# A change to a kernel

A Trainium2 kernel in raw Bass. Each change is traced through the code before it is run; then its result is given, and at the end why.

## The inputs

From the reference program:

~~~python
kernel_name = 'mk_vit_tower_cls_d1_tok_img768_r4_f1ec3d'
~~~

The reference program's inputs, by name, type and shape:

~~~text
x: float32 [64, 3, 96, 96]
cls_tok: float32 [1, 1, 192]
L0_tok_W: float32 [192, 768]
L0_tok_b: float32 [192]
L0_attn_qkv_w: float32 [576, 192]
L0_attn_qkv_b: float32 [576]
L0_attn_ln_g: float32 [192]
L0_attn_ln_b: float32 [192]
L0_ffn_f_know: float32 [128, 192, 128]
L0_ffn_r_know: float32 [128, 128, 192]
L0_ffn_W_fk: float32 [192, 64]
L0_ffn_b_fk: float32 [64]
L0_ffn_W_rk: float32 [192, 64]
L0_ffn_b_rk: float32 [64]
L0_ffn_emb_fk: float32 [128, 64]
L0_ffn_emb_rk: float32 [128, 64]
~~~

## The kernel

This version passes the check below. Parts that the changes do not touch are left out, as marked.

~~~python
import numpy as np
import concourse.bass as bass
from concourse import mybir
from contextlib import ExitStack
F32 = mybir.dt.float32
BF16 = mybir.dt.bfloat16
I32 = mybir.dt.int32
U32 = mybir.dt.uint32
ALU = mybir.AluOpType
ACT = mybir.ActivationFunctionType
AX = mybir.AxisListType
BATCH, CH, IMG, PATCH = 64, 3, 96, 16
HP = IMG // PATCH
TOK = HP * HP + 1
D = 192
DH = D // 2
# ... lines 17 to 19 left out
HALVES = 2
# ... lines 21 to 23 left out
G_IMG = 8
# ... lines 25 to 28 left out
SUB = G_IMG // 2 * CH * HP
LINE = PATCH * IMG
VG = 3
VGROUPS = HEADS // VG
VW = HD + 1
EXPERTS, RANK, DS, TOPK = 128, 128, 64, 4
TOKENS = BATCH * TOK
ROWS = 128
TTILES = -(-TOKENS // ROWS)
PTOK = TTILES * ROWS
LAST = TOKENS - (TTILES - 1) * ROWS
# ... lines 40 to 57 stand in the diff
FREED = EXPERTS // 2
EARLY = FREED * 256 // (CHUNK * D)
def tiles_of(g):
    return list(range(READY[g - 1], READY[g])) if g >= 1 else []
def ring_order():
    uses = [("pixels", 0, u) for u in range(4)]
    uses += [("project", 0, n) for n in range(2)] + [("pixels", 1, u) for u in range(4)]
    for g in range(GROUPS + 1):
        if g + 1 < GROUPS:
            uses += [("project", g + 1, n) for n in range(2)]
        uses += [("turned", t, 0) for t in tiles_of(g)]
        if g + 2 < GROUPS:
# ... lines 70 to 76 stand in the diff
def tower(nc, x, cls_tok, tok_w, tok_b, qkv_w, qkv_b, ln_g, ln_b,
          f_know, r_know, w_fk, b_fk, w_rk, b_rk, emb_fk, emb_rk, out):
    ctx = ExitStack()
    with ctx:
        phase = [ctx]
        def sb(name, shape, dt=F32):
            return phase[0].enter_context(nc.sbuf_tensor(name, shape, dt))
        def sem(name):
            return ctx.enter_context(nc.semaphore(name))
        bank = [ctx.enter_context(nc.psum_tensor(f"bank{i}", [128, 512], F32)) for i in range(8)]
        h2_dram = nc.dram_tensor("h2_dram", [PTOK, D], F32, kind="Internal").ap()
        wide_dram = [nc.dram_tensor(f"wide_dram{b}", [SLOTS, D], F32, kind="Internal").ap() for b in range(2)]
        mid_dram = [nc.dram_tensor(f"mid_dram{b}", [SLOTS, RANK], F32, kind="Internal").ap() for b in range(2)]
        ident = sb("ident", [128, 128])
        ones = sb("ones", [128, 128])
        before = sb("before", [128, 128], BF16)
        after = sb("after", [128, 128], BF16)
        upto = sb("upto", [128, 128], BF16)
        ones_bf = sb("ones_bf", [128, 1], BF16)
        iota_n = sb("iota_n", [128, EXPERTS])
        iota_blk = sb("iota_blk", [128, BLOCKS])
        r_mat = sb("r_mat", [DH + 1, 2, 2 * EXPERTS])
# ... lines 99 to 105 left out
        idxf = sb("idxf", [ROWS, TTILES, 2, TOPK])
        wts = sb("wts", [ROWS, TTILES, 2, TOPK])
        slots = sb("slots", [ROWS, TTILES, 2 * TOPK], I32)
        owner = sb("owner", [1, 2, 2, BLOCKS], I32)
        step_has = sb("step_has", [1, 2, STEPS])
        steps_f = sb("steps_f", [1, 2])
        half_has = sb("half_has", [1, STEPS])
        half_f = sb("half_f", [1, 1])
        half_used = sb("half_used", [1, 1], I32)
        steps_used = sb("steps_used", [1, 2, 2], I32)
# ... lines 116 to 121 stand in the diff
        tmp_col = sb("tmp_col", [128, 1])
        phase[0] = ExitStack()
# ... lines 124 to 136 left out
        embT = sb("embT", [DS, 2, EXPERTS])
# ... lines 138 to 140 left out
        phase[0].close()
        phase[0] = ctx
        x2b = sb("x2b", [ROWS, SPREAD, D])
        rank = []
        phase[0] = ExitStack()
# ... lines 146 to 152 stand in the diff
        phase[0] = ExitStack()
        rank.append(sb("rank1", [ROWS, BATCHES[1][1] - BATCHES[1][0], 2 * EXPERTS]))
        phase[0].close()
        phase[0] = ExitStack()
        gat = [sb(f"gat{i}", [ROWS, TOPK, D]) for i in range(2)]
        acc = [sb(f"acc{i}", [ROWS, 2, D]) for i in range(2)]
        comb = [sb(f"comb{i}", [ROWS, RANK]) for i in range(2)]
        phase[0].close()
        phase[0] = ctx
        rank_room = sb("rank_room", [ROWS, 10, 2 * EXPERTS])
        phase[0] = ExitStack()
        x2t = [sb(f"x2t{i}", [ROWS, D]) for i in range(3)]
        x2T = [sb(f"x2T{i}", [DH + 1, 2, ROWS]) for i in range(3)]
        logit = [sb(f"logit{i}", [ROWS, 2, EXPERTS]) for i in range(3)]
        escr = sb("escr", [ROWS, 2, EXPERTS])
        hot = [sb(f"hot{i}", [ROWS, 2, TOPK, EXPERTS], BF16) for i in range(3)]
# ... lines 169 to 175 stand in the diff
        rt = sb("rt", [128, TILES + 3])
        top8 = [sb(f"top8_{i}", [ROWS, 2, 8]) for i in range(3)]
        idx8 = [sb(f"idx8_{i}", [ROWS, 2, 8], U32) for i in range(3)]
        nmax = [sb(f"nmax{i}", [ROWS, 2]) for i in range(3)]
        etop = sb("etop", [ROWS, 3, 2, TOPK])
# ... lines 181 to 184 left out
        phase[0] = ExitStack()
        diag = sb("diag", [128, 2, 128])
        phase[0].close()
        phase[0] = ctx
        pick = sb("pick", [ROWS, 2 * TOPK, EXPERTS])
        cnt_i = sb("cnt_i", [128, 2], I32)
        nblk_i = sb("nblk_i", [128, 2], I32)
        nblk = sb("nblk", [128, 2], BF16)
        cum = sb("cum", [128, 2])
# ... lines 194 to 199 stand in the diff
        lines = [sb(f"lines{s}", [SUB, LINE]) for s in range(2)]
        patches = [sb(f"patches{s}", [SUB, HALVES, HP, 128]) for s in range(2)]
# ... lines 202 to 209 stand in the diff
        xnT = sb("xnT", [DH, 2, G_IMG, TOK])
        xnT_rep = sb("xnT_rep", [DH, 2 * G_IMG, VG, TOK])
# ... lines 212 to 231 left out
        phase[0].close()
        phase[0] = ExitStack()
        matrices = sb("matrices", [128, EXPERTS * 256])
        phase[0].close()
        phase[0] = ctx
# ... lines 237 to 240 left out
        weights_ready = sem("weights_ready")
        cleared = sem("cleared")
# ... lines 243 to 249 stand in the diff
        dve_step = sem("dve_step")
        embn_ready = sem("embn_ready")
# ... lines 252 to 268 left out
        slot_step = sem("slot_step")
# ... lines 270 to 292 left out
        idx_done = sem("idx_done")
# ... lines 294 to 301 left out
        hot_ready = sem("hot_ready")
# ... lines 303 to 306 left out
        plan_ev = [sem(f"plan_ev{b}") for b in range(2)]
        slot_ready = sem("slot_ready")
        scattered = [sem(f"scattered{t}") for t in range(BATCHES[0][1])] + [sem("scattered_rest")]
        f_loaded = sem("f_loaded")
        r_early = sem("r_early")
        r_late = [sem(f"r_late{n}") for n in range(EXPERTS // CHUNK - EARLY)]
        xs_loaded = [[sem(f"xs_loaded{p}_{r}") for r in range(RING)] for p in range(4)]
        t_filled = [sem(f"t_filled{p}") for p in range(4)]
        t_copied = [sem(f"t_copied{p}") for p in range(4)]
        y_filled = [sem(f"y_filled{p}") for p in range(4)]
        y_copied = [sem(f"y_copied{p}") for p in range(4)]
        y_stored = [[sem(f"y_stored{p}_{r}") for r in range(RING)] for p in range(4)]
# ... lines 319 to 331 left out
        def _(sp):
            sp.sem_inc(stored, 1)
            for p in range(4):
                for r in range(RING):
# ... lines 336 to 346 left out
            for dst, src in (
# ... lines 348 to 354 left out
                    (br_col[:, 0:1], b_fk.rearrange("(p o) -> p o", o=1)),
                    (br_col[:, 1:2], b_rk.rearrange("(p o) -> p o", o=1))):
# ... lines 357 to 371 stand in the diff
                    rows = h2_dram[bass.ds(g * G_IMG * TOK, G_IMG * TOK), :]
                    view = rows.rearrange("(t a n) d -> n t a d", a=2, n=TOK)
                    for lo, hi in ((0, 32), (32, TOK)):
                        sp.dma_start(view[lo:hi, :, a, :], h2[64 * a + lo:64 * a + hi]).then_inc(stored, 16)
            def load_lines(g1):
                for s in range(2):
                    sp.wait_ge(patches_ready, 2 * (g1 - 1) + s + 1)
                    row = g1 * (2 * SUB) + s * SUB
                    sp.dma_start(lines[s][:], lines_view[bass.ds(row, SUB), :]).then_inc(lines_loaded[s], 16)
# ... lines 381 to 383 left out
            def reload(g):
                sp.wait_ge(stored, 64 * (g + 1) + 1)
                if g > 0:
                    sp.wait_ge(h2r_loaded, 16 * g)
                lo, hi = READY[g], READY[g + 1]
                sp.dma_start(h2r[:, lo:hi, :], h2_tiles[:, lo:hi, :]).then_inc(h2r_loaded, 16)
            sp.wait_ge(tail_zeroed, 16)
            def load_f(chunks):
                for n in chunks:
                    dst = matrices[0:DH, n * CHUNK * 256:(n + 1) * CHUNK * 256].rearrange("p (n k) -> p n k", k=256)
                    sp.dma_start(dst, f_view[:, n * CHUNK:(n + 1) * CHUNK, :]).then_inc(f_loaded, 16)
# ... lines 395 to 407 stand in the diff
                    sp.wait_ge(cat_ready, 2 * GROUPS)
                    sp.wait_ge(queries_filled, GROUPS)
# ... lines 410 to 415 left out
            load_f(range(4, EXPERTS // CHUNK))
            def load_rows(ph, s, r):
                layer, b = PHASES[ph]
                src, width = ((wide_dram[b], D), (mid_dram[b], RANK))[layer]
                rows = src[bass.ds((s * RING + r) * (SB * ROWS), SB * ROWS), :]
                sp.dma_start(xs[r][:, :, 0:width], rows.rearrange("(k p) d -> p k d", p=ROWS))\
                  .then_inc(xs_loaded[ph][r], 16)
            def load_r(n, landed):
                dst = matrices[:, n * CHUNK * D:(n + 1) * CHUNK * D].rearrange("p (n k) -> p n k", k=D)
                sp.dma_start(dst, r_view[:, n * CHUNK:(n + 1) * CHUNK, :]).then_inc(landed, 16)
# ... lines 426 to 460 stand in the diff
                for r in range(RING):
                    if ahead:
                        sp.wait_ge(t_filled[ph], used * RING + (r + 1))
                        load_rows(ph + 1, 0, r)
# ... lines 465 to 471 stand in the diff
                        sp.sem_inc(y_stored[ph + 1][r], 1)
                sp.sem_inc(experts_done[ph], 1)
            def rows_of_second():
                sp.wait_ge(scattered[-1], 64 * (BATCHES[1][1] - BATCHES[1][0]))
            def mid_rows(b):
                for i in range(2):
                    sp.wait_ge(mid_out[i], 64 * len(range(i, BATCHES[b][1], 2)))
            sp.wait_ge(plan_ev[0], 4)
            for t in range(*BATCHES[0]):
                sp.wait_ge(scattered[t], 64)
            sp.wait_ge(plan_ev[1], 4)
            for r in range(RING):
# ... lines 484 to 490 left out
            for r in range(RING):
                load_rows(2, 0, r)
            for n in range(1, EXPERTS // CHUNK - EARLY):
# ... lines 494 to 504 left out
        def _(pool):
            step = [0]
            def link(ins):
                step[0] += 1
                ins.then_inc(pool_step, 1)
                pool.wait_ge(pool_step, step[0])
            pool.memset(zeros[:], 0.0).then_inc(consts, 1)
# ... lines 512 to 538 left out
            def regroup(g1, s):
# ... lines 540 to 544 left out
                for half in range(HALVES):
                    w = LINE // HALVES
                    src = lines[s][:, half * w:(half + 1) * w].rearrange("q (r w c) -> q w r c", r=8, c=PATCH)
# ... lines 548 to 550 left out
            def sums(g, k):
# ... lines 552 to 558 left out
                half = qk_pad[g % 2][64:128, q * n:(q + 1) * n, :]
# ... lines 560 to 564 left out
                pool.tensor_tensor(qk_sum[64:128], half[:, :, 0:TOK], half[:, :, 2:PAD], ALU.add).then_inc(sums_ready, 1)
                pool.wait_ge(sums_ready, 2 * g + k + 1)
                pool.tensor_tensor(half[:, :, 1:1 + TOK], half[:, :, 1:1 + TOK], qk_sum[64:128], ALU.add)\
# ... lines 568 to 570 left out
            def residual(g):
                pool.wait_ge(h_ready, 2 * (g + 1))
                pool.wait_ge(res_used, g + 1)
                pool.tensor_tensor(h_res[:], h[:], v_bias[:, None, :].to_broadcast([SPAN, TILES, D]),
                                   ALU.add).then_inc(res_ready, 1)
# ... lines 576 to 591 left out
            sums(0, 0)
            sums(0, 1)
# ... lines 594 to 601 stand in the diff
                take(pool)
                for e in range(TOPK):
                    pool.indirect_dma_start(wide_dram[b], bass.IndirectOffsetOnAxis(ap=slots[:, t, e:e + 1], axis=0),
                                            x2b[:, t - BATCHES[b][0], :], None)\
                        .then_inc(scattered[min(t, BATCHES[0][1])], 16)
# ... lines 607 to 610 left out
            def gather(layer, b, t):
                i = t % 2
                for e in range(TOPK):
                    k = layer * TOPK + e
                    pool.indirect_dma_start(gat[i][:, e, :], None, wide_dram[b],
                                            bass.IndirectOffsetOnAxis(ap=slots[:, t, k:k + 1], axis=0))\
                        .then_inc(gathered[layer][i], 16)
            def scatter_mid(b, t):
                pool.wait_ge(mid_ready, t + 1)
                take(pool)
                for e in range(TOPK):
                    pool.indirect_dma_start(mid_dram[b],
                                            bass.IndirectOffsetOnAxis(ap=slots[:, t, TOPK + e:TOPK + e + 1], axis=0),
                                            comb[t % 2][:], None).then_inc(mid_out[t % 2], 16)
            for b, (lo, hi) in enumerate(BATCHES):
# ... lines 626 to 633 stand in the diff
                for t in range(lo, min(lo + 2, hi)):
                    gather(0, b, t)
# ... lines 636 to 639 left out
            for b, (lo, hi) in enumerate(BATCHES):
# ... lines 641 to 648 left out
        def _(pe):
            pe.sem_inc(p_transposed, 2)
            for p in range(4):
                pe.sem_inc(t_filled[p], RING)
# ... lines 653 to 657 left out
            def room():
                if fills[0] >= 4:
                    pe.wait_ge(setup_ev, fills[0] - 3)
                return fill_banks[fills[0]]
            def token_weights():
                for kt in range(CH * HALVES):
                    b = room()
# ... lines 665 to 722 left out
            def embed(g1, j, first):
# ... lines 724 to 730 left out
                for kt in range(CH * HALVES):
                    c, half = divmod(kt, HALVES)
# ... lines 733 to 820 left out
            def route_transpose(t):
# ... lines 822 to 824 left out
                src = x2b[:, t, :] if t < BATCHES[0][1] else x2t[t % 3][:]
# ... lines 826 to 842 left out
            def ranks_before(t):
                pe.wait_ge(hot_ready, t + 1)
                if t == BATCHES[1][0]:
                    pe.wait_ge(plan_ev[0], 4)
# ... lines 847 to 850 left out
            def plan(b, part):
                pe.wait_ge(plan_ev[b], part + 1)
# ... lines 853 to 962 left out
            def experts(ph):
                layer, b = PHASES[ph]
# ... lines 965 to 971 stand in the diff
                    for k in range(SB):
                        for j in range(parts):
                            src = xs[r][:, k, j:D:2] if layer == 0 else xs[r][:, k, 0:RANK]
# ... lines 975 to 1001 stand in the diff
                        if r + 1 < RING:
                            transposed(s, r + 1)
                        else:
                            with pe.If(s + 1 < used):
                                transposed(s + 1, 0)
                        products(s, r, starts)
            for ph in range(4):
                if ph == 0:
                    pe.wait_ge(plan_ev[1], 4)
                    pe.wait_ge(f_loaded, 16 * (EXPERTS // CHUNK))
# ... lines 1012 to 1020 left out
        def _(act):
            act.sem_inc(ring_emptied, 2)
            act.sem_inc(pT_copied, 1)
            act.sem_inc(y_copied[0], RING)
            for p in range(4):
                act.sem_inc(t_copied[p], 2)
            act.wait_ge(consts, 1)
            for a, n, w in ((pixT[:].rearrange("p a b c d -> p (a b c) d"), HALVES * CH * G_IMG, 64),
                            (qk_pad[0][:], 2 * QUADS * G_IMG, PAD), (qk_pad[1][:], 2 * QUADS * G_IMG, PAD)):
                act.activation(a, zeros[:, None, 0:w].to_broadcast([128, n, w]), ACT.Copy)\
                   .then_inc(cleared, 1)
            act.wait_ge(cleared, 3)
            def pixels(g1):
                for u in range(4):
                    s, half = divmod(u, 2)
# ... lines 1036 to 1039 left out
                    src = bank[n % 2][:, 0:HP * SUB].rearrange("p (k b n) -> p k b n", k=CH, b=4)
                    dst = pixT[:, half, :, s * 4:(s + 1) * 4, 1:TOK]
                    act.activation(dst, src, ACT.Copy).then_inc(ring_emptied, 1)
            def copy_xnT(g):
                for f in range(2):
                    act.wait_ge(xn_transposed, 2 * g + f + 1)
                    src = bank[2 + 3 * f][0:DH, :].rearrange("p (k a n) -> p k a n", k=2, a=4)[:, :, :, 0:TOK]
                    act.activation(xnT[:, :, 4 * f:4 * f + 4, :], src, ACT.Copy).then_inc(xnT_copied, 1)
            def replicate(g):
                act.wait_ge(xnT_copied, 2 * (g + 1))
                act.activation(xnT_rep[:], xnT[:].rearrange("p k (i o) n -> p (k i) o n", o=1)
                               .to_broadcast([DH, 2 * G_IMG, VG, TOK]), ACT.Copy).then_inc(rep_ready, 1)
            def pad(g, m, copies=(0, 1)):
# ... lines 1053 to 1056 left out
                src = bank[n % 2][64 * (m % 2):64 * (m % 2) + 64, 0:G_IMG * TOK].rearrange("p (i n) -> p i n", n=TOK)
                for c in copies:
                    half = slice(64 * c, 64 * c + 64)
# ... lines 1060 to 1077 left out
            def copy_pT(g, j):
                act.wait_ge(p_transposed, TILES * g + j + 3)
                act.activation(probsT[:, j % 2].rearrange("p a b -> p (a b)"), bank[7][0:VG * TOK, 0:VGROUPS * SPAN],
                               ACT.Copy).then_inc(pT_copied, 1)
# ... lines 1082 to 1119 left out
            def route_rank(t):
                b = int(t >= BATCHES[1][0])
                act.wait_ge(rank_filled, t + 1)
                act.activation(rank[b][:, t - BATCHES[b][0], :], bank[3][:, 0:256], ACT.Copy).then_inc(rank_copied, 1)
# ... lines 1124 to 1188 left out
            lo, hi = BATCHES[1]
            for t in range(lo, hi):
                if t - lo < BATCHES[0][1]:
# ... lines 1192 to 1194 left out
            def experts(ph):
                layer, b = PHASES[ph]
# ... lines 1197 to 1215 stand in the diff
                        dst = xsT[r % 2][0:kp, :].rearrange("p (k c) -> p k c", k=SB)[:, :, 0:parts * ROWS]
                        act.activation(dst, src, ACT.Copy).then_inc(t_copied[ph], 1)
# ... lines 1218 to 1223 stand in the diff
            act.wait_ge(plan_ev[1], 4)
            for ph in range(4):
                experts(ph)
        @block.vector
        def _(dve):
            step = [0]
            def link(ins):
                step[0] += 1
                ins.then_inc(dve_step, 1)
                dve.wait_ge(dve_step, step[0])
# ... lines 1234 to 1236 left out
            def root_guess(y, a, steps):
                dve.tensor_scalar(y.bitcast(I32), a.bitcast(I32), -0.5, float(0x5f3759df), ALU.mult, ALU.add)\
                   .then_inc(steps, 1)
            def root_newton(y, a, t, steps, n, i):
                dve.wait_ge(steps, n + 3 * i + 1)
                dve.tensor_tensor(t, y, y, ALU.mult).then_inc(steps, 1)
                dve.wait_ge(steps, n + 3 * i + 2)
                dve.scalar_tensor_tensor(t, t, -0.5, a, ALU.mult, ALU.mult).then_inc(steps, 1)
                dve.wait_ge(steps, n + 3 * i + 3)
                dve.scalar_tensor_tensor(y, t, 1.5, y, ALU.add, ALU.mult).then_inc(steps, 1)
# ... lines 1247 to 1251 left out
                dve.wait_ge(steps, n + ROOT)
            dve.wait_ge(consts, 2)
# ... lines 1254 to 1259 stand in the diff
            link(dve.tensor_scalar(tmp_col[:], neigh[:], 0.0, SCALE * (1 + BETA), ALU.is_equal, ALU.mult))
            link(dve.scalar_tensor_tensor(qk_scale[:, 0:1], neigh[:], -SCALE * BETA, tmp_col[:], ALU.mult, ALU.add))
# ... lines 1262 to 1280 left out
            def biases():
# ... lines 1282 to 1287 left out
                for q in range(2):
                    n = slice(q * QUADS, (q + 1) * QUADS)
                    last = dve.tensor_scalar(qk_bias[:, n], qk_bias[:, n], qk_scale[:, q:q + 1], None, ALU.mult)
# ... lines 1291 to 1330 left out
            def embedded(g1, f):
# ... lines 1332 to 1334 left out
                dve.tensor_tensor(h[:, 2 * f:2 * f + 2, :],
                                  bank[2 + 3 * f][0:SPAN, 0:2 * D].rearrange("p (t d) -> p t d", t=2),
                                  tok_bias[:, None, :].to_broadcast([SPAN, 2, D]), ALU.add).then_inc(h_ready, 1)
# ... lines 1338 to 1379 left out
            def normalise(g1):
                for j in range(TILES):
                    if j == 0 and not (isinstance(g1, int) and g1 == 0):
                        dve.wait_ge(xn_transposed, 2 * g1)
                    dve.tensor_scalar(xn[:, j, :], h[:, j, :], mv[:, j, 0:1], rr[0:SPAN, j:j + 1],
                                      ALU.subtract, ALU.mult).then_inc(xn_ready, 1)
            def values(g, f):
                mask = head_mask[:, None, :, 0:HD].to_broadcast([VG * TOK, 2 * VGROUPS, VG, HD])
                dve.wait_ge(v_filled, 4 * g + f + 1)
                src = bank[VALUE_BANK[f]][0:VG * TOK, 0:2 * D]
# ... lines 1390 to 1401 left out
            def finish(g, j):
# ... lines 1403 to 1406 left out
                dve.tensor_tensor(att[:], o[:, :, 0:HD], rsum[:, :, None].to_broadcast([SPAN, HEADS, HD]),
                                  ALU.mult).then_inc(o_read, 1)
# ... lines 1409 to 1417 left out
            def queries(g):
                dve.wait_ge(queries_filled, g + 1)
                for m in range(2):
                    src = bank[7][64 * m:64 * m + 64, 0:G_IMG * TOK].rearrange("p (i n) -> p i n", n=TOK)
                    for c in range(2):
                        half = slice(64 * c, 64 * c + 64)
# ... lines 1424 to 1454 left out
            def attention(g, columns):
# ... lines 1456 to 1459 left out
                parts = [(t, h) for t in SLOTTED.get(g, []) for h in range(2)]
# ... lines 1461 to 1506 left out
            def route_top(t):
# ... lines 1508 to 1515 left out
                dve.tensor_scalar(nmax[i][:], top8[i][:, :, 0], -1.0, None, ALU.mult).then_inc(nmax_ready, 1)
# ... lines 1517 to 1520 left out
                dve.tensor_copy(idxf[:, t], idx8[i][:, :, 0:TOPK]).then_inc(idx_done, 1)
# ... lines 1522 to 1524 left out
                dve.tensor_tensor(
                    hot[i][:].rearrange("p r k n -> p (r k) n"),
                    iota_n[:, None, :].to_broadcast([ROWS, 2 * TOPK, EXPERTS]),
                    idxf[:, t].rearrange("p r k -> p (r k)")[:, :, None].to_broadcast([ROWS, 2 * TOPK, EXPERTS]),
                    ALU.is_equal).then_inc(hot_ready, 1)
            def weights(ts):
                n, lo, hi = READY.index(ts[0]), ts[0], ts[-1] + 1
                parts = [(lo, min(hi, lo + 3 - lo % 3)), (min(hi, lo + 3 - lo % 3), hi)]
                parts = [p for p in parts if p[0] < p[1]]
                dve.wait_ge(exp_done, hi)
                for a, b in parts:
                    c = slice(a % 3, a % 3 + b - a)
                    last = dve.tensor_reduce(s4[:, c, :], etop[:, c], axis=AX.X, op=ALU.add)
                last.then_inc(wt_step, 1)
                dve.wait_ge(wt_step, 4 * n + 1)
                for a, b in parts:
                    c = slice(a % 3, a % 3 + b - a)
                    last = dve.scalar_tensor_tensor(den[:, c, :], zsum[:, c, :], 1e-8, s4[:, c, :], ALU.mult, ALU.add)
                last.then_inc(wt_step, 1)
                dve.wait_ge(wt_step, 4 * n + 2)
                for a, b in parts:
# ... lines 1546 to 1549 left out
                for a, b in parts:
                    c = slice(a % 3, a % 3 + b - a)
                    last = dve.tensor_tensor(wts[:, a:b], etop[:, c],
                                             iden[:, c, :, None].to_broadcast([ROWS, b - a, 2, TOPK]), ALU.mult)
                last.then_inc(wt_step, 1)
            def plan(b, part):
                if part == 0:
                    dve.wait_ge(hot_used, BATCHES[b][1])
# ... lines 1558 to 1572 stand in the diff
                elif part == 2:
                    dve.wait_ge(plan_ps, 3 * b + 2)
                    link(dve.tensor_copy(base_b[:], bank[3][:, 0:256]))
                    for r in range(2):
                        last = dve.tensor_scalar(passed[:, r, :], iota_blk[:], cum[:, r:r + 1], None, ALU.is_ge)
                    last.then_inc(plan_ev[b], 1)
                else:
                    dve.wait_ge(plan_ps, 3 * b + 3)
                    ended = bank[3][0:1, 0:2 * BLOCKS].rearrange("p (r n) -> p r n", r=2)
# ... lines 1582 to 1601 stand in the diff
                        srank[:, part * EXPERTS:(part + 1) * EXPERTS], ALU.is_equal, ALU.mult,
# ... lines 1603 to 1610 stand in the diff
            embedded(0, 1)
# ... lines 1612 to 1630 left out
            for t in range(*BATCHES[1]):
                for half in range(2):
                    slot(1, t, half)
            def combine(layer, t):
                i = t % 2
                width = (RANK, D)[layer]
                done = layer * (TOPK - 1) * TTILES + (TOPK - 1) * t
                dve.wait_ge(gathered[layer][i], 64 * (t // 2 + 1))
                for e in range(TOPK):
                    we = wts[:, t, layer, e:e + 1]
# ... lines 1641 to 1654 left out
                    else:
                        ins.then_inc((mid_ready, rows_ready)[layer], 1)
# ... lines 1657 to 1675 left out
~~~

## The check

Each version is built for the chip and then run in the instruction-level simulator with its race detector on. The run must end, and the outputs must be finite and agree with the reference within bounds. A version can fail by a data race, a semaphore race, a deadlock, NaN or inf, wrong values, a read of memory that it has not written, or a refusal by the build. The simulator fills memory that was never written with NaN and refuses most reads of bytes that still belong to an earlier tile.

## Change 1, to the kernel above

~~~diff
--- before.py
+++ after.py
@@ -40,18 +40,20 @@
 DONE = [TOKENS if g == GROUPS - 1 else (g + 1) * G_IMG * TOK for g in range(GROUPS)]
 READY = [0] + [DONE[g] // ROWS for g in range(GROUPS - 1)] + [TTILES]
 BATCHES = ((0, READY[5]), (READY[5], TTILES))
-W = 64
 SPREAD = max(hi - lo for lo, hi in BATCHES)
-MAX_BLOCKS = (SPREAD * ROWS * TOPK + EXPERTS * (W - 1)) // W
 SB = 2
 RING = 4
 BODY = SB * RING
-OWNED = BODY * ROWS // W
-STEPS = -(-MAX_BLOCKS // OWNED)
-BLOCKS = STEPS * OWNED
-SLOTS = BLOCKS * W
+FIRST = 32
+HELD = EXPERTS * FIRST
+PER_TILE = ROWS // FIRST
+FIXED = HELD // (BODY * ROWS)
+MAX_BLOCKS = (SPREAD * ROWS * TOPK + EXPERTS * (ROWS - 1 - FIRST)) // ROWS
+STEPS = -(-MAX_BLOCKS // BODY)
+BLOCKS = STEPS * BODY
+ALL_STEPS = FIXED + STEPS
+SLOTS = ALL_STEPS * BODY * ROWS
 PHASES = ((0, 0), (0, 1), (1, 0), (1, 1))
-DEPTH = (4, 2)
 VALUE_BANK = (4, 6, 2, 5)
 WARM = (12, 0, 24, 16)
 CHUNK = 16
@@ -70,7 +72,6 @@
             uses += [("pixels", g + 2, u) for u in range(4)]
         uses += [("logits", t, 0) for t in tiles_of(g)]
     return {use: n for n, use in enumerate(uses)}
-ZEROED = (3, 3, 4, 4)
 RING_USE = ring_order()
 SLOTTED = {7: list(range(BATCHES[0][1]))}
 SCATTERED = {g: SLOTTED.get(g, []) for g in range(GROUPS - 1)}
@@ -116,6 +117,7 @@
         part_i = sb("part_i", [128, 1], I32)
         part_b = sb("part_b", [128, 2], I32)
         part_head = sb("part_head", [128, 1])
+        past_first = sb("past_first", [128, 1])
         head_rows = sb("head_rows", [128, HEADS_PER_QUAD])
         neigh = sb("neigh", [128, 1])
         qk_scale = sb("qk_scale", [128, 2])
@@ -146,7 +148,7 @@
         rank.append(sb("rank0", [ROWS, BATCHES[0][1], 2 * EXPERTS]))
         phase[0].close()
         phase[0] = ExitStack()
-        os_late = [sb(f"os{i}", [W, SB * ROWS // W, D]) for i in (2, 3)]
+        os_late = [sb(f"os{i}", [ROWS, SB, D]) for i in (2, 3)]
         phase[0].close()
         phase[0] = ctx
         rank0_room = sb("rank0_room", [ROWS, BATCHES[0][1], 2 * EXPERTS])
@@ -169,7 +171,7 @@
         phase[0].close()
         phase[0] = ctx
         xs = [sb(f"xs{r}", [ROWS, SB, D]) for r in range(RING)]
-        os_ = [sb(f"os{i}", [W, SB * ROWS // W, D]) for i in range(2)] + os_late
+        os_ = [sb(f"os{i}", [ROWS, SB, D]) for i in range(2)] + os_late
         xsT = [sb(f"xsT{i}", [128, SB * 256]) for i in range(2)]
         va = sb("va", [128, TILES + 3])
         rr = sb("rr", [128, TILES + 3])
@@ -194,6 +196,7 @@
         base_c = sb("base_c", [128, 2])
         base_b = sb("base_b", [128, 2 * EXPERTS])
         passed = sb("passed", [128, 2, BLOCKS], BF16)
+        moved = sb("moved", [ROWS, 2 * EXPERTS])
         srank = sb("srank", [ROWS, 2 * EXPERTS])
         slotf = [sb(f"slotf{i}", [ROWS, 2 * TOPK]) for i in range(2)]
         phase[0] = ExitStack()
@@ -202,8 +205,7 @@
         pixT = sb("pixT", [128, HALVES, CH, G_IMG, 64])
         tok_wT = sb("tok_wT", [128, CH * HALVES, D])
         tok_bias = sb("tok_bias", [SPAN, D])
-        ZW = 64 * STEPS
-        zeros = sb("zeros", [128, ZW])
+        zeros = sb("zeros", [128, D])
         qk_pad = [sb("qk_pad0", [128, 2 * QUADS * G_IMG, PAD])]
         qk_sum = sb("qk_sum", [128, QUADS * G_IMG, TOK])
         xn = sb("xn", [SPAN, TILES, D])
@@ -243,7 +245,6 @@
         cls_loaded = sem("cls_loaded")
         pool_step = sem("pool_step")
         consts = sem("consts")
-        zeroed = [sem(f"zeroed{i}") for i in range(4)]
         tail_zeroed = sem("tail_zeroed")
         setup_ps = sem("setup_ps")
         setup_ev = sem("setup_ev")
@@ -357,15 +358,6 @@
                 sp.dma_start(dst, src, allow_slow_non_contiguous=True).then_inc(w_loaded, 16)
             sp.wait_ge(consts, 1)
             sp.dma_start(h2_dram[TOKENS:PTOK, :], zeros[0:PTOK - TOKENS, 0:D]).then_inc(tail_zeroed, 16)
-            def zero_slots(g):
-                for i, dram, width, groups in ((0, wide_dram[0], D, range(0, 3)), (1, wide_dram[1], D, range(3, 6)),
-                                               (2, mid_dram[0], RANK, range(0, 4)), (3, mid_dram[1], RANK, range(2, 6))):
-                    if g in groups:
-                        k = SLOTS * width // 128 // ZW // len(groups)
-                        view = dram.rearrange("(p r) d -> p (r d)", p=128).rearrange("p (k z) -> p k z", z=ZW)
-                        n = g - groups[0]
-                        sp.dma_start(view[:, n * k:(n + 1) * k, :], zeros[:, None, :].to_broadcast([128, k, ZW]))\
-                          .then_inc(zeroed[i], 16)
             def store_group(g):
                 sp.wait_ge(h2_ready, TILES * (g + 1))
                 for a in range(2):
@@ -395,13 +387,11 @@
             for g in range(GROUPS):
                 if g + 3 < GROUPS:
                     load_lines(g + 3)
-                zero_slots(g)
                 if g == GROUPS - 2:
                     sp.wait_ge(h_ready, 2 * GROUPS)
                     sp.wait_ge(ring_emptied, 2 + RING_USE["pixels", GROUPS - 1, 3] + 1)
                     load_f(range(0, 2))
-                    for i in range(4):
-                        sp.wait_ge(zeroed[i], 16 * ZEROED[i])
+                    sp.wait_ge(cleared, 3)
                     sp.wait_ge(scores_done, TILES * (GROUPS - 1))
                     load_f(range(2, 3))
                 if g == GROUPS - 1:
@@ -426,35 +416,37 @@
             def expert_rows(ph, ahead):
                 layer, b = PHASES[ph]
                 out_width = (RANK, D)[layer]
-                used = sp.value_load(steps_used[0:1, b, layer:layer + 1], min_val=1, max_val=STEPS)
+                used = sp.value_load(steps_used[0:1, b, layer:layer + 1], min_val=FIXED + 1, max_val=ALL_STEPS)
                 def store(s, r, copied):
                     sp.wait_ge(y_copied[ph], copied)
                     rows = wide_dram[b][bass.ds(s * (RING * SB * ROWS) + r * (SB * ROWS), SB * ROWS), 0:out_width]
-                    sp.dma_start(rows.rearrange("(k p) d -> p k d", p=W), os_[r][:, :, 0:out_width])\
+                    sp.dma_start(rows.rearrange("(k p) d -> p k d", p=ROWS), os_[r][:, :, 0:out_width])\
                       .then_inc(y_stored[ph][r], 16)
                 def next_rows(s):
                     for r in range(RING):
                         sp.wait_ge(t_filled[ph], s * RING + (r + 1))
                         load_rows(ph, s, r)
                         store(s - 1, r, s * RING + (r + 1))
+                for s in range(1, FIXED):
+                    next_rows(s)
                 if ph == 1:
-                    half = sp.value_load(half_used[0:1, 0:1], min_val=1, max_val=STEPS)
-                    with sp.Fori(1, STEPS) as s, sp.If(s < half):
+                    half = sp.value_load(half_used[0:1, 0:1], min_val=FIXED, max_val=ALL_STEPS)
+                    with sp.Fori(FIXED, ALL_STEPS) as s, sp.If(s < half):
                         next_rows(s)
                     for n in range(EARLY):
                         with sp.If(half + n < used):
                             s = half + n
-                            s.max_val = STEPS - 1
+                            s.max_val = ALL_STEPS - 1
                             next_rows(s)
                         if n == 0:
                             sp.wait_ge(y_filled[ph], half * RING)
                         load_r(n, r_early)
                     with sp.Fori(EARLY, STEPS) as n, sp.If(half + n < used):
                         s = half + n
-                        s.max_val = STEPS - 1
+                        s.max_val = ALL_STEPS - 1
                         next_rows(s)
                 else:
-                    with sp.Fori(1, STEPS) as s, sp.If(s < used):
+                    with sp.Fori(FIXED, ALL_STEPS) as s, sp.If(s < used):
                         next_rows(s)
                 if ahead:
                     ahead()
@@ -465,7 +457,7 @@
                     store(used - 1, r, used * RING + (r + 1))
             def expert_end(ph):
                 layer, b = PHASES[ph]
-                used = sp.value_load(steps_used[0:1, b, layer:layer + 1], min_val=1, max_val=STEPS)
+                used = sp.value_load(steps_used[0:1, b, layer:layer + 1], min_val=FIXED + 1, max_val=ALL_STEPS)
                 for r in range(RING):
                     sp.wait_ge(y_stored[ph][r], used * 16 + 1)
                     if ph < 3:
@@ -594,8 +586,6 @@
             for s in range(2):
                 regroup(2, s)
             def scatter_x2(b, t):
-                if t == BATCHES[b][0]:
-                    pool.wait_ge(zeroed[b], 16 * 3)
                 pool.wait_ge(slot_ready, t + 1)
                 if b == 1:
                     pool.wait_ge(xb_ready, t - BATCHES[1][0] + 1)
@@ -626,8 +616,6 @@
                 for t in range(lo, hi):
                     if t not in sum(SCATTERED.values(), []):
                         scatter_x2(b, t)
-            for i in (2, 3):
-                pool.wait_ge(zeroed[i], 16 * ZEROED[i])
             for b, (lo, hi) in enumerate(BATCHES):
                 pool.wait_ge(experts_done[b], 1)
                 take(pool)
@@ -965,7 +953,7 @@
                 parts = (2, 1)[layer]
                 kp = (DH, RANK)[layer]
                 width = (RANK, D)[layer]
-                used = pe.value_load(steps_used[0:1, b, layer:layer + 1], min_val=1, max_val=STEPS)
+                used = pe.value_load(steps_used[0:1, b, layer:layer + 1], min_val=FIXED + 1, max_val=ALL_STEPS)
                 def transposed(s, r):
                     pe.wait_ge(xs_loaded[ph][r], 16 * (s + 1))
                     pe.wait_ge(t_copied[ph], s * RING + r + 1)
@@ -975,27 +963,44 @@
                             c = k * 256 + j * ROWS
                             last = pe.transpose(bank[r % 2][0:kp, c:c + ROWS], src, ident[:])
                     last.then_inc(t_filled[ph], 1)
+                def room(s, r):
+                    pe.wait_ge(t_copied[ph], s * RING + r + 3)
+                    pe.wait_ge(y_copied[ph], s * RING + r + 1)
+                def first_products(s, r):
+                    room(s, r)
+                    for k in range(SB):
+                        for j in range(parts):
+                            for q in range(PER_TILE):
+                                c = k * 256 + j * ROWS + q * FIRST
+                                n = ((s * RING + r) * SB + k) * PER_TILE + q
+                                at = n * (256, D)[layer] + j * ROWS
+                                last = pe.matmul(
+                                    bank[2 + r][q * FIRST:(q + 1) * FIRST, k * width:(k + 1) * width],
+                                    xsT[r % 2][0:kp, c:c + FIRST], matrices[0:kp, at:at + width],
+                                    start=j == 0, stop=j == parts - 1)
+                    last.then_inc(y_filled[ph], 1)
                 def products(s, r, starts):
-                    pe.wait_ge(t_copied[ph], s * RING + r + 3)
-                    pe.wait_ge(y_copied[ph], s * RING + (RING + r + 1 - DEPTH[layer]))
+                    room(s, r)
                     for k in range(SB):
-                        for half in range(2):
-                            out_bank, n = (bank[2 + r], 2 * k + half) if layer == 0 else (bank[2 + 2 * (r % 2) + k], half)
-                            for j in range(parts):
-                                c = k * 256 + j * ROWS + half * W
-                                last = pe.matmul(
-                                    out_bank[0:W, n * width:(n + 1) * width], xsT[r % 2][0:kp, c:c + W],
-                                    matrices[0:kp, bass.ds(starts[(r * SB + k) * 2 + half] + j * ROWS, width)],
-                                    start=j == 0, stop=j == parts - 1)
+                        for j in range(parts):
+                            c = k * 256 + j * ROWS
+                            last = pe.matmul(
+                                bank[2 + r][:, k * width:(k + 1) * width], xsT[r % 2][0:kp, c:c + ROWS],
+                                matrices[0:kp, bass.ds(starts[r * SB + k] + j * ROWS, width)],
+                                start=j == 0, stop=j == parts - 1)
                     last.then_inc(y_filled[ph], 1)
                 for n in range(WARM[ph]):
                     pe.matmul(bank[7][:, 0:ROWS], ident[:], ones[:], start=True, stop=True)
                 if ph == 2:
                     pe.wait_ge(r_late[-1], 16)
                 transposed(0, 0)
-                with pe.Fori(0, STEPS) as s, pe.If(s < used):
+                for s in range(FIXED):
+                    for r in range(RING):
+                        transposed(s + (r + 1) // RING, (r + 1) % RING)
+                        first_products(s, r)
+                with pe.Fori(FIXED, ALL_STEPS) as s, pe.If(s < used):
                     _, starts = nc.values_load_multi_w_load_instructions(
-                        owner[0:1, b, layer, bass.ds(s * OWNED, OWNED)], engines=[mybir.EngineType.PE],
+                        owner[0:1, b, layer, bass.ds((s - FIXED) * BODY, BODY)], engines=[mybir.EngineType.PE],
                         min_val=0, max_val=(EXPERTS - 1) * (256, D)[layer],
                         skip_runtime_bounds_check_because="owner is clamped to the experts where it is computed")
                     for r in range(RING):
@@ -1197,19 +1202,14 @@
                 parts = (2, 1)[layer]
                 kp = (DH, RANK)[layer]
                 width = (RANK, D)[layer]
-                used = act.value_load(steps_used[0:1, b, layer:layer + 1], min_val=1, max_val=STEPS)
+                used = act.value_load(steps_used[0:1, b, layer:layer + 1], min_val=FIXED + 1, max_val=ALL_STEPS)
                 def results(s, r):
                     act.wait_ge(y_filled[ph], s * RING + r + 1)
                     act.wait_ge(y_stored[ph][r], 16 * s + 1)
-                    if layer == 0:
-                        last = act.activation(os_[r][:, :, 0:width],
-                                              bank[2 + r][0:W, :].rearrange("p (n w) -> p n w", w=width), ACT.Copy)
-                    else:
-                        for k in range(SB):
-                            src = bank[2 + 2 * (r % 2) + k][0:W, 0:2 * width].rearrange("p (n w) -> p n w", w=width)
-                            last = act.activation(os_[r][:, 2 * k:2 * k + 2, :], src, ACT.Copy)
-                    last.then_inc(y_copied[ph], 1)
-                with act.Fori(0, STEPS) as s, act.If(s < used):
+                    act.activation(os_[r][:, :, 0:width],
+                                   bank[2 + r][:, 0:SB * width].rearrange("p (k w) -> p k w", w=width), ACT.Copy)\
+                       .then_inc(y_copied[ph], 1)
+                def step(s):
                     for r in range(RING):
                         act.wait_ge(t_filled[ph], s * RING + (RING + r + 1))
                         src = bank[r % 2][0:kp, :].rearrange("p (k c) -> p k c", k=SB)[:, :, 0:parts * ROWS]
@@ -1218,6 +1218,10 @@
                         if r > 0:
                             results(s, r - 1)
                     results(s, RING - 1)
+                for s in range(FIXED):
+                    step(s)
+                with act.Fori(FIXED, ALL_STEPS) as s, act.If(s < used):
+                    step(s)
                 if ph < 3:
                     act.wait_ge(y_copied[ph], used * RING + RING)
                     act.sem_inc(y_copied[ph + 1], RING)
@@ -1254,6 +1258,7 @@
             dve.tensor_scalar(part_b[:, 0:1], part_i[:], 6, 1, ALU.logical_shift_right, ALU.bitwise_and)
             link(dve.tensor_scalar(part_b[:, 1:2], part_i[:], 4, 3, ALU.logical_shift_right, ALU.bitwise_and))
             dve.tensor_copy(part_head[:], part_b[:, 1:2])
+            dve.tensor_scalar(past_first[:], part_i[:], -float(FIRST), float(HELD - FIRST), ALU.mult, ALU.add)
             link(dve.tensor_copy(neigh[:], part_b[:, 0:1]))
             for hh in range(HEADS_PER_QUAD):
                 dve.tensor_scalar(head_rows[:, hh:hh + 1], part_head[:], float(hh), None, ALU.is_equal)
@@ -1558,15 +1563,15 @@
                     cnt = bank[3][:, 0:256].rearrange("p (r n) -> p r n", r=2)
                     link(dve.tensor_tensor(diag[:], cnt, ident[:, None, :].to_broadcast([128, 2, 128]), ALU.mult))
                     link(dve.tensor_reduce(cum[:], diag[:], axis=AX.X, op=ALU.add))
-                    link(dve.tensor_scalar(cnt_i[:], cum[:], float(W - 1), None, ALU.add))
-                    link(dve.tensor_scalar(nblk_i[:], cnt_i[:], 6, None, ALU.logical_shift_right))
+                    link(dve.tensor_scalar(cnt_i[:], cum[:], float(ROWS - 1 - FIRST), None, ALU.add))
+                    link(dve.tensor_scalar(nblk_i[:], cnt_i[:], 7, None, ALU.logical_shift_right))
                     dve.tensor_copy(nblk[:], nblk_i[:]).then_inc(plan_ev[b], 1)
                 elif part == 1:
                     dve.wait_ge(plan_ev[b], 1)
                     dve.wait_ge(plan_ps, 3 * b + 1)
                     link(dve.tensor_copy(cum[:], bank[3][:, 0:2]))
                     link(dve.tensor_tensor(base_c[:], cum[:], nblk[:], ALU.subtract))
-                    link(dve.tensor_scalar(base_c[:], base_c[:], float(W), None, ALU.mult))
+                    link(dve.tensor_scalar(base_c[:], base_c[:], float(ROWS), past_first[:, 0:1], ALU.mult, ALU.add))
                     for r in range(2):
                         last = dve.tensor_scalar(diag[:, r, :], ident[:], base_c[:, r:r + 1], None, ALU.mult)
                     last.then_inc(plan_ev[b], 1)
@@ -1582,20 +1587,24 @@
                     for r in range(2):
                         dve.tensor_scalar(owner[:, b, r, :], ended[:, r, :], float(EXPERTS - 1), float((256, D)[r]),
                                           ALU.min, ALU.mult)
-                    link(dve.tensor_scalar(step_has[:], bank[3][0:1, 0:2 * BLOCKS].rearrange("p (r s n) -> p r s n", r=2, n=OWNED)[:, :, :, 0],
+                    link(dve.tensor_scalar(step_has[:], bank[3][0:1, 0:2 * BLOCKS].rearrange("p (r s n) -> p r s n", r=2, n=BODY)[:, :, :, 0],
                                            float(EXPERTS), None, ALU.is_lt))
                     if b == 1:
-                        link(dve.tensor_scalar(half_has[:], bank[3][0:1, 0:BLOCKS].rearrange("p (s n) -> p s n", n=OWNED)[:, :, 0],
+                        link(dve.tensor_scalar(half_has[:], bank[3][0:1, 0:BLOCKS].rearrange("p (s n) -> p s n", n=BODY)[:, :, 0],
                                                float(FREED), None, ALU.is_lt))
                         link(dve.tensor_reduce(half_f[:], half_has[:], axis=AX.X, op=ALU.add))
-                        link(dve.tensor_scalar(half_used[:], half_f[:], 1.0, None, ALU.max))
+                        link(dve.tensor_scalar(half_used[:], half_f[:], float(FIXED), None, ALU.add))
                     link(dve.tensor_reduce(steps_f[:], step_has[:], axis=AX.X, op=ALU.add))
-                    dve.tensor_copy(steps_used[:, b, :], steps_f[:]).then_inc(plan_ev[b], 1)
+                    dve.tensor_scalar(steps_used[:, b, :], steps_f[:], float(FIXED), None, ALU.add).then_inc(plan_ev[b], 1)
             def slot(b, t, part):
                 i = t % 2
+                here = rank[b][:, t - BATCHES[b][0], :]
                 if part == 0:
-                    dve.tensor_tensor(srank[:], rank[b][:, t - BATCHES[b][0], :], base_b[:], ALU.add).then_inc(slot_step, 1)
-                    dve.wait_ge(slot_step, 2 * t + 1)
+                    dve.scalar_tensor_tensor(moved[:], here, float(FIRST), base_b[:], ALU.is_ge, ALU.mult)\
+                       .then_inc(slot_step, 1)
+                    dve.wait_ge(slot_step, 3 * t + 1)
+                    dve.tensor_tensor(srank[:], here, moved[:], ALU.add).then_inc(slot_step, 1)
+                    dve.wait_ge(slot_step, 3 * t + 2)
                 for e in range(part * TOPK, (part + 1) * TOPK):
                     last = dve.scalar_tensor_tensor(
                         pick[:, e, :], iota_n[:], idxf[:, t].rearrange("p r k -> p (r k)")[:, e:e + 1],
@@ -1603,8 +1612,9 @@
                         accum_out=slotf[i][:, e:e + 1])
                 if part == 1:
                     last.then_inc(slot_step, 1)
-                    dve.wait_ge(slot_step, 2 * t + 2)
-                    dve.tensor_copy(slots[:, t, :], slotf[i][:]).then_inc(slot_ready, 1)
+                    dve.wait_ge(slot_step, 3 * t + 3)
+                    dve.scalar_tensor_tensor(slots[:, t, :], idxf[:, t].rearrange("p r k -> p (r k)"), float(FIRST),
+                                             slotf[i][:], ALU.mult, ALU.add).then_inc(slot_ready, 1)
             projections()
             dve.wait_ge(cls_loaded, 32)
             embedded(0, 0)
~~~

### Trace

1. The hunks, in the diff's order.
 - Constants: `W` goes; `FIRST = 32`, `HELD`, `PER_TILE`, `FIXED`, `STEPS`, `BLOCKS`, `ALL_STEPS` and `SLOTS` are redefined; `DEPTH` and `ZEROED` go.
 - SBUF: `past_first` and `moved` are added; `os_` becomes `[ROWS, SB, D]`; `zeros` becomes `[128, D]`.
 - The `zeroed` semaphores, `zero_slots`, its calls and all its waits (SP, Pool twice) go; SP gains `wait_ge(cleared, 3)`.
 - SP `expert_rows` and `expert_end`: fixed steps in Python, then dynamic steps.
 - PE: `first_products` writes 32-partition slices of banks 2 to 5; `products` uses 128 rows.
 - ACT: `results` reads `bank[2 + r]`; `step(s)` is shared by both loops.
 - DVE: `past_first`, counts with shift 7, base, owner and steps, and `slot` with three steps per tile.

2. Constants. TOKENS = 64*37 = 2368 and TTILES = 19. With eight groups of 296 tokens, READY[5] = 1480//128 = 11, so the batches have 11 and 8 tiles and SPREAD = 11. HELD = 4096 and FIXED = 4. MAX_BLOCKS = (5632 + 128*95)//128 = 139, STEPS = 18, BLOCKS = 144, ALL_STEPS = 22, SLOTS = 22528. Two rows of BLOCKS are 288 fp32, within a 512-column bank. The old BLOCKS was 14*16 = 224, so `passed` shrinks. An `os_` buffer falls from 3072 to 1536 bytes per partition, and `zeros` from 3584 to 768. `moved` costs 1024 bytes, so space closes as a net decrease in these buffers.

3. Does the slot arithmetic agree on both sides? For expert e, `past_first` = -32e + 4064. `base_c` = 128*E + 4064 - 32e, where E is the count of earlier overflow blocks. For rank 5, `moved` = 0, `srank` = 5 and the last instruction gives 32e + 5. For rank 32, the sum is 32 + 128E + 4064 - 32e + 32e = 4096 + 128E, the first overflow row. The values are far below 2^24. Count 32 gives (32+95)>>7 = 0, count 33 gives 1, and count 161 gives 2. The formulas hold.

4. Are `moved` and `srank` ordered on DVE? The increments for tile t end at 3t+1, 3t+2 and 3t+3, each followed by the matching wait. The next tile's `moved` comes after the wait for 3t+3. The waits are met in order. `past_first` is issued before `link(dve.tensor_copy(neigh...))`, many instructions and linked waits before plan part 1 reads it; its input `part_i` was already read by the `part_b` lines.

5. Does `first_products` name the right experts? At s=0, r=0, k=0, q=0..3, n = 0..3; at s=3, r=3, k=1, q=3, n = (15*2+1)*4+3 = 127. Rows 32n to 32n+31 are at partitions q*32 of tile k. The output starts at 0, 32, 64 or 96, which are column-tile starts. In the bank, j=0 starts each quadrant and j=1 adds; k=1 starts only after k=0 is finished. The Trainium skill's PSUM page says `first_mm` clears written bits per bank and quadrant, not data, so the completed k=0 columns keep their values. Layer 1 uses 2*192 = 384 columns, within one bank.

6. PE and ACT counts. `t_copied` starts at 2: at s=0, r=0 the product waits 3, the first copy. `y_copied` starts at RING for each phase: at s=1, r=0 the wait is 5, the read of the same bank at s=0. Transpose (1,0) waits `t_copied` 5, meaning three copies, so bank 0's copy at (0,2) is done. At s=3, r=3 the last fixed trip issues `transposed(4, 0)`, and the dynamic loop resumes with `transposed(4, 1)`. This needs used >= 5. Batch 0 has 5632 assignments if every row is routed, above 4096, so at least one overflow. Batch 1 has 4096, so zero overflow needs every expert at exactly 32, which random routing does not give. Closed for the drawn inputs.

7. SP counts. `next_rows(1)`, r=0 waits `t_filled` 5, reloads `xs[0]`, and stores step 0 after `y_copied` 5. Row k*128+p matches `os_[p, k]`. In phase 1, `half` = 4 + the count of dynamic steps that begin below expert 64. `load_r` waits `y_filled` half*4, after every fixed step and every dynamic step touching those experts. EARLY = 5 chunks cover 15360 columns, within 64*256 = 16384. This closes.

8. What did the removed `zero_slots` cover? The old trip for `wide_dram[0]` had k = 14336*192/128/896/3 = 8, so three groups filled the whole tensor, and the other three were filled likewise. Who writes those bytes now? `wide_dram` is written by `scatter_x2` only at rows in `slots`, and later by `store`. `mid_dram` is written only by `scatter_mid`. Both are `kind="Internal"`, and `h2_dram`'s tail fill covers another tensor.

9. Are all loaded rows scattered? `load_rows(0, s, r)` reads 256 consecutive rows, and the fixed steps cover rows 0 to 4095. Expert e owns 32 of them. The mean count in batch 0 is 44 if every row routes, but any expert with 20 tokens leaves rows 32e+20 to 32e+31 unwritten. In batch 1 the mean is at most 32, so many experts fall short. Overflow blocks of 128 are also mostly unfilled: an expert with 44 tokens fills 12 rows and leaves 116. Unwritten rows are therefore certain whenever a block is partial. The simulator holds NaN there.

10. Does the NaN stay harmless? `xs[r]` takes it, then `pe.transpose(bank[r % 2]..., src, ident[:])`. As arithmetic, `in.T @ identity` would multiply NaN by zero and spread it to all 128 token columns. The Trainium skill's TensorE page describes the transpose as a matmul with `transpose_mode` on and identity as one operand, and does not say how NaN in another row behaves. If it passes data through, the NaN stays in its column, the product rows for unused slots are NaN, and ACT copies them to `os_`, which SP stores to `wide_dram`. Gathers read only used slots, so that path could leave the output finite. Even then NaN appears in PSUM, in SBUF and in the stores, which is NaN on the way.

11. Remaining places. `zeros` may be overwritten by `matrices` loads: its readers are ACT's three clears, closed by `wait_ge(cleared, 3)`, and the tail fill, closed by `wait_ge(tail_zeroed, 16)`. Pool's removed waits ordered only the fills against scatters, and the fills are gone as well.

12. Weighing. The index arithmetic, PSUM groups and semaphore counts close on the printed lines. The fault met first is the loss of the fill: phase 0's first loads bring in NaN from partial expert blocks on every schedule. It is expected to surface as NaN at the transpose or product. The remaining doubt is whether NaN in ungathered rows is tolerated and the transpose is pure movement; then the version would pass.

Verdict before the run: it produces NaN or inf (chance of passing: 36 in 100).

### Result

The version failed with a data race.

~~~text
RaceCondition: Single-core race (core 0)
WRITE(hot1) without proper synchronization with prior op READ(top8_0) which is Activation instruction #88, but this WRITE is only synchronized with Activation instructions through #81.
Prior Instruction I-7119 : ACT Activation out=[dt.float32@etop_set:[[24, 128], [1, 4]]] in=[dt.float32@top8_0_set:[[16, 128], [1, 4]], dt.float32@nmax0_set:[[2, 128], [1, 1]], 1, 0] func=ActivationFunctionType.Exp 
Current Instruction I-8739 : DVE TensorTensor wait:S[idx_done]>=2 out=[dt.bfloat16@hot1_set:[[1024, 128], [1, 1024]]] in=[dt.float32@iota_n_set:[[128, 128], [0, 8], [1, 128]], dt.float32@idxf_set+8:[[152, 128], [1, 8], [0, 128]]] op=AluOpType.is_equal  update:S[hot_ready]++1
~~~

## Trying a fix

DVE's write of `hot1` lacks an order behind ACT instruction #88, which reads `top8_0`; its waits cover ACT only through #81. The two tensors must share bytes. The closed phase holding `x2t`, `x2T`, `logit`, `escr` and `hot` takes 2304+3072+3072+1024+6144 = 15616 bytes per partition, with `hot1` at 11520 to 13568. Its overlay was `xs` 6144, `os_` 6144 and `xsT` 4096, together 16384. The new `os_` line gives its first two buffers only 3072, so the overlay ends at 13312. `va`, `rr`, `rt` and then `top8_0` follow, inside `hot1`, while routing uses both. A repair must cover the missing 2304 bytes. A 3072-byte room behind `os_` restores the former offsets of `xsT`, `va` and `top8_0`. The other shrunken pair, `os_late`, lies under `rank0_room`, which keeps its size.

~~~diff
--- before.py
+++ after.py
@@ -173,4 +173,5 @@
         xs = [sb(f"xs{r}", [ROWS, SB, D]) for r in range(RING)]
         os_ = [sb(f"os{i}", [ROWS, SB, D]) for i in range(2)] + os_late
+        os_room = sb("os_room", [ROWS, 2 * SB, D])
         xsT = [sb(f"xsT{i}", [128, SB * 256]) for i in range(2)]
         va = sb("va", [128, TILES + 3])
~~~

The overlay is 16384 bytes again, above 15616, so `top8_0` and its neighbours leave the bytes of `hot`. The room takes back only what the two `os_` buffers gave up; `moved` adds 1024, but `owner`, `iota_blk` and `passed` shrink by more, so space should close. The main doubt is the removed fill: unused slot rows still carry NaN through the transposes, and the first race may have hidden a refusal of them. Chance of passing: 70 in 100.

The patched version produced NaN or inf.

~~~text
NonfiniteError: wide_dram0 has 31296 nan elements, 63.671875%
~~~

### A second try, on top of the first

The first fault is gone: the race between `hot1` and `top8_0` no longer shows. The fault it hid is the one that trace steps 8 and 9 name. `wide_dram0` with 31296 NaN elements, 63.671875 percent, means a read of 49152 elements: 256 rows of `D` = 192, one `load_rows` transfer. Of them 163 whole rows, 163*192 = 31296, were never scattered, and the load itself is refused before any transpose. The removed `zero_slots` set this off, and `mid_dram` has the same gap. A repair must fill all `SLOTS` = 22528 rows of both tensors before their scatters. `zeros` is now 192 wide and a partition holds 176 rows, not divisible by three, so each group takes whole rows between rounded bounds. The waits of Pool, and of SP before chunk 2 overwrites `zeros`, must return too.

~~~diff
--- before.py
+++ after.py
@@ -73,4 +73,5 @@
         uses += [("logits", t, 0) for t in tiles_of(g)]
     return {use: n for n, use in enumerate(uses)}
+ZEROED = (3, 3, 4, 4)
 RING_USE = ring_order()
 SLOTTED = {7: list(range(BATCHES[0][1]))}
@@ -247,4 +248,5 @@
         pool_step = sem("pool_step")
         consts = sem("consts")
+        zeroed = [sem(f"zeroed{i}") for i in range(4)]
         tail_zeroed = sem("tail_zeroed")
         setup_ps = sem("setup_ps")
@@ -360,4 +362,15 @@
             sp.wait_ge(consts, 1)
             sp.dma_start(h2_dram[TOKENS:PTOK, :], zeros[0:PTOK - TOKENS, 0:D]).then_inc(tail_zeroed, 16)
+            def zero_slots(g):
+                for i, dram, width, groups in ((0, wide_dram[0], D, range(0, 3)), (1, wide_dram[1], D, range(3, 6)),
+                                               (2, mid_dram[0], RANK, range(0, 4)), (3, mid_dram[1], RANK, range(2, 6))):
+                    if g in groups:
+                        per = SLOTS // 128
+                        n = g - groups[0]
+                        first, end = n * per // len(groups), (n + 1) * per // len(groups)
+                        view = dram.rearrange("(p r) d -> p r d", p=128)
+                        sp.dma_start(view[:, first:end, :],
+                                     zeros[:, None, 0:width].to_broadcast([128, end - first, width]))\
+                          .then_inc(zeroed[i], 16)
             def store_group(g):
                 sp.wait_ge(h2_ready, TILES * (g + 1))
@@ -389,8 +402,11 @@
                 if g + 3 < GROUPS:
                     load_lines(g + 3)
+                zero_slots(g)
                 if g == GROUPS - 2:
                     sp.wait_ge(h_ready, 2 * GROUPS)
                     sp.wait_ge(ring_emptied, 2 + RING_USE["pixels", GROUPS - 1, 3] + 1)
                     load_f(range(0, 2))
+                    for i in range(4):
+                        sp.wait_ge(zeroed[i], 16 * ZEROED[i])
                     sp.wait_ge(cleared, 3)
                     sp.wait_ge(scores_done, TILES * (GROUPS - 1))
@@ -588,4 +604,6 @@
                 regroup(2, s)
             def scatter_x2(b, t):
+                if t == BATCHES[b][0]:
+                    pool.wait_ge(zeroed[b], 16 * ZEROED[b])
                 pool.wait_ge(slot_ready, t + 1)
                 if b == 1:
@@ -618,4 +636,6 @@
                     if t not in sum(SCATTERED.values(), []):
                         scatter_x2(b, t)
+            for i in (2, 3):
+                pool.wait_ge(zeroed[i], 16 * ZEROED[i])
             for b, (lo, hi) in enumerate(BATCHES):
                 pool.wait_ge(experts_done[b], 1)
~~~

Each tensor's parts join to rows 0 to 175 of all 128 partitions, so every loaded row is written. The counts reach 48, 48, 64 and 64 by group 5, before SP's wait in group 6 and Pool's waits, so nothing deadlocks. `zeros` at 42240 to 43008 lies only under chunk 2, behind those waits. The remaining risk is a fault in the fixed steps or the early `load_r`, which this refusal came too soon to show. Chance of passing: 77 in 100.

The patched version passed the check.

The pass confirms both repairs together: the room parts `top8_0` from `hot1`, and the fill writes rows that no scatter reaches. The room was also run alone, and there the race no longer showed before the load was refused. The fill was never run without the room, and the patched version was not run on a chip. The removal of `zero_slots` and the saved `os_` space are given up. "A repair must fill all" is too strong: rows loaded unscattered suffice.

## Why change 1 failed

The first rule comes from the code: after `phase[0].close()`, the later `ctx` tensors reuse the closed tensors' bytes, so a late tensor must share no bytes with a closed one that is still in use, unless waits keep their uses apart. Before the change the two full-size `os_` buffers kept that distance.

The second rule comes from the run: the simulator refuses a load of bytes that nothing has written, even where no gather would use the result. `zero_slots` and the waits on `zeroed` protected `load_rows` before the change.

A chip could be harmed by the overlap as well. The overview page of the Trainium skill calls unsynchronised concurrent access to the same memory a real hazard, and mask values could replace the maxima that Exp reads. By the same sums `idx8` and `etop` fell inside `hot2`.

The trace in hindsight. Step 2 went wrong in what it left out; its sums hold. It noted that "An `os_` buffer falls from 3072 to 1536 bytes per partition" and concluded that "space closes as a net decrease". It assumed that shrinking a buffer can only be safe. The printed `phase[0].close()` before `xs`, and the allocation order after it, showed that `os_` was also cover over `hot`. Adding up both groups would have found the overlap.

Steps 8 and 9 found a real second fault, the lost fill, but step 12 was wrong in calling it "the fault met first", since the race was reported before it. Step 12 also expected NaN to surface at the transpose or product, where the simulator refused the load, and it held that the version would pass if NaN were tolerated, where the race alone fails it. Step 10 looked for the harm at the transpose and left open whether the output could stay finite. The run after the first patch stopped on the source tensor `wide_dram0`, so that question never arose. The patched version fills all four slot tensors again. The counts in steps 3 and 7 hold.

To carry over. When a change shrinks or moves a tensor allocated over a closed stack phase, add up the bytes of both groups and check that no later tensor shares bytes with a closed tensor that is still in use, unless waits keep their uses apart. When it removes a fill, check that every row still loaded has another writer ordered before the load, even if its result is never used.
